# A change to a kernel

A Trainium2 kernel in raw Bass. Each change is traced through the code before it is run; then its result is given, and at the end why.

## The inputs

From the reference program:

~~~python
kernel_name = 'mk_flamingo_gated_d2_seqx_r4_d6b766'
~~~

The reference program's inputs, by name, type and shape:

~~~text
x: float32 [2, 1024, 256]
ctx_1024: float32 [2, 77, 256]
mask_BxS2_bk0: bool [2, 77]
g_xattn: float32 [2]
g_ffn: float32 [2]
L0_xattn_ln_x_g: float32 [256]
L0_xattn_ln_x_b: float32 [256]
L0_xattn_ln_l_g: float32 [256]
L0_xattn_ln_l_b: float32 [256]
L0_xattn_q_gamma: float32 [64]
L0_xattn_k_gamma: float32 [64]
L0_xattn_W_q: float32 [256, 256]
L0_xattn_W_kv: float32 [256, 512]
L0_xattn_W_out: float32 [256, 256]
L0_xattn_b_out: float32 [256]
L0_ffn_W_fc: float32 [1024, 256]
L0_ffn_W_proj: float32 [256, 1024]
L1_xattn_Wq: float32 [256, 1024]
L1_xattn_bq: float32 [1024]
L1_xattn_Wk: float32 [256, 1024]
L1_xattn_bk: float32 [1024]
L1_xattn_Wv: float32 [256, 1024]
L1_xattn_bv: float32 [1024]
L1_xattn_Wo: float32 [1024, 256]
L1_xattn_bo: float32 [256]
L1_xattn_ln_gamma: float32 [256]
L1_xattn_ln_beta: float32 [256]
L1_ffn_Wr: float32 [256, 8]
L1_ffn_br: float32 [8]
L1_ffn_ln_g: float32 [256]
L1_ffn_ln_b: float32 [256]
L1_ffn_W1: float32 [8, 256, 1024]
L1_ffn_b1: float32 [8, 1024]
L1_ffn_W2: float32 [8, 1024, 256]
L1_ffn_b2: float32 [8, 256]
~~~

## The kernel

This version passes the check below. Parts that the changes do not touch are left out, as marked.

~~~python
import itertools
from contextlib import ExitStack
import numpy as np
import concourse.bass as bass
from concourse import mybir
F32 = mybir.dt.float32
F32R = mybir.dt.float32r
U8 = mybir.dt.uint8
U32 = mybir.dt.uint32
I32 = mybir.dt.int32
ALU = mybir.AluOpType
ACT = mybir.ActivationFunctionType
AX = mybir.AxisListType
ds = bass.ds
P = 128
B, S, D = 2, 1024, 256
# ... lines 17 to 20 left out
NG = NT // GT
BG = NG // B
C = 77
H0, E0 = 4, 64
KEYS = S + C
KPAD = KEYS + 1
KT = S // P + 1
F = 1024
FC = F // P
H1 = 16
HK = H1 * C
# ... lines 32 to 39 left out
COLUMNS = dict(lnlg=KC, lnlb=KC, lnxg=KC, lnxb=KC, qgam=1, kgam=1, bk1=FC, bv1=FC, leg=KC, leb=KC, b1=E * FC)
# ... lines 41 to 44 left out
def spike_edges(steps=5, beta=0.9, threshold=1.0):
    f = np.float32
    def spikes(y):
        mem, count = f(0), 0
        for _ in range(steps):
# ... lines 50 to 77 left out
    def __init__(self, eng, sem, base=0):
        self.eng, self.sem, self.base, self.n = eng, sem, base, 0
# ... lines 80 to 87 left out
def layers_kernel(nc, t):
# ... lines 89 to 91 left out
    class Region:
        def __init__(self, at):
            self.at = at
        def take(self, name, shape, dt=F32):
            place = ExitStack()
            if self.at:
                place.enter_context(nc.sbuf_tensor(f"under_{name}", [P, self.at], F32))
            tensor = place.enter_context(nc.sbuf_tensor(name, shape, dt))
            place.close()
            self.at += 8 * -(-int(np.prod(shape[1:])) // 8)
            return tensor
    sem = lambda name: ctx.enter_context(nc.semaphore(name))
    PS = ctx.enter_context(nc.psum_tensor("PS", [P, 8, 512], F32))
    PSf = PS[:].rearrange("p k n -> p (k n)")
    XR = sb(ctx, "XR", [P, NT, ROW])
    X = XR[:, :, 0:D]
# ... lines 108 to 111 left out
    tg = sb(ctx, "tg", [P, 4])
    tg5 = sb(ctx, "tg5", [P, 1])
# ... lines 114 to 125 left out
    column = lambda name: cols[:, starts[name]:starts[name] + COLUMNS[name]]
    lnlg, lnlb, lnxg, lnxb, qgam, kgam, bk1, bv1, leg, leb = (column(n) for n in list(COLUMNS)[:-1])
    b1f = column("b1")
    LG = sb(ctx, "LG", [P, NT, E])
    upper = sb(ctx, "upper", [P, P])
    onesq = sb(ctx, "onesq", [P, P])
    iotas = sb(ctx, "iotas", [P, 3, SLOTS])
    iota_low = sb(ctx, "iota_low", [P, P])
    slot = sb(ctx, "slot", [P, NT], I32)
    source = sb(ctx, "source", [P, SLOTS], U32)
# ... lines 136 to 148 stand in the diff
    onecol = att.take("onecol", [P, 1])
    wqkv = att.take("wqkv", [P, KC, 3 * D])
    wout = att.take("wout", [P, H0, D])
    boutb = att.take("boutb", [P, D])
    masku = att.take("masku", [P, B, C], U8)
    ssum = att.take("ssum", [P, 2, 2 * H0])
    rms2 = att.take("rms2", [P, 2, 2 * H0])
    rrms = att.take("rrms", [P, 2, 2 * H0])
    rl = att.take("rl", [P, 2, 2, GT])
    project = Region(att.at)
    lnT = project.take("lnT", [P, KC, GN])
    sq = project.take("sq", [P, 2, 2 * D])
    qk2 = project.take("qk2", [P, 2, 2 * H0, 2, E0])
    assert project.at <= FOLD_TOP
    EB = 4
    EX = att.take("EX", [P, EB, 2, GN])
    sumP = att.take("sumP", [P, 2, GN])
    sumD = att.take("sumD", [P, 2, GN])
    OT = att.take("OT", [P, 2, GN])
    assert att.at <= TOP
    fold = Region(FOLD_LOW)
# ... lines 170 to 183 stand in the diff
    kc0 = fold.take("kc0", [33, B, HK], F32R)
    top = Region(TOP)
    wfcH = top.take("wfcH", [P, KC, F], F32R)
    wfcL = top.take("wfcL", [P, KC, F], F32R)
    wprojT = top.take("wprojT", [P, FC, D])
    wfc = top.take("wfc", [P, KC, F])
    ffn = Region(0)
    hT = ffn.take("hT", [P, FC, GN])
    zTH = ffn.take("zTH", [P, KC, GN], F32R)
    zTL = ffn.take("zTL", [P, KC, GN], F32R)
    relu = ffn.take("relu", [P, 2, GN])
    spikes = ffn.take("spikes", [P, GN])
    assert ffn.at <= CROSS_LOW
    middle = Region(MIDDLE)
# ... lines 198 to 201 left out
    assert middle.at <= TOP
    cross = Region(CROSS_LOW)
# ... lines 204 to 219 left out
    assert cross.at <= MIDDLE
    cross = Region(TOP)
# ... lines 222 to 224 left out
    assert cross.at <= TOP + 2 * KC * F
    cross = Region(TOP + 2 * KC * F)
    pcT = cross.take("pcT", [P, HC, P])
    x3T = cross.take("x3T", [P, 2, D])
    moe = Region(0)
    w2 = moe.take("w2", [P, E, FC, D])
    moe = Region(MIDDLE)
# ... lines 232 to 235 left out
    moe = Region(TOP)
# ... lines 237 to 249 left out
    (ctx_in, wts_in, vec_in, cols_in, wv_in, wo_in, wk_in, wqT_in, vwo_done, vwo_read, ffn_in, spilled,
     kw_in, vw_in, cross_in, w2_in, b2_in, rows_out) = sems(
         "ctx_in wts_in vec_in cols_in wv_in wo_in wk_in wqT_in vwo_done vwo_read ffn_in spilled "
         "kw_in vw_in cross_in w2_in b2_in rows_out")
    (ident_set, zero_set, ones_set, const_set, tanh_ready, gam_scaled,
     wout_scaled, lnb_scaled, waited_pool, waited_dve, dve_own, route_own) = sems(
         "ident_set zero_set ones_set const_set tanh_ready gam_scaled "
         "wout_scaled lnb_scaled waited_pool waited_dve dve_own route_own")
# ... lines 258 to 261 left out
    (rows_set, s_done, max_ready, shift_done, shift_ready, st_done, exp_done, pv_done, pool_summed,
     dve_summed, sum_done, rl_ready, ot_ready, proj_done, proj_added) = sems(
         "rows_set s_done max_ready shift_done shift_ready st_done exp_done pv_done pool_summed "
         "dve_summed sum_done rl_ready ot_ready proj_done proj_added")
    (fold_done, fold_read, zeroed, fold_high, wfc_split) = sems(
         "fold_done fold_read zeroed fold_high wfc_split")
# ... lines 268 to 285 left out
    x_in = [sem(f"x_in{k}") for k in range(NG)]
    vw_out = sem("vw_out")
    xe_in = [sem(f"xe_in{k}") for k in range(4)]
    out_rows = [sem(f"out_rows{k}") for k in range(2)]
    VECS = 4
# ... lines 291 to 293 left out
    PAIRS0 = BG * H0 // 2
    PP = PAIRS0 * B
    key_rows = lambda j: P if j < KT - 1 else C
    def dve_norm(dve, own, groups, context):
        for g in groups:
            dve.wait_ge(x_in[g], 16)
            for i in range(GT * g, GT * g + GT):
                own.add(dve.bn_stats(stats[:, i, :], X[:, i, :]))
# ... lines 302 to 311 left out
            if g == 2:
                dve.wait_ge(root_out, 2)
                own.add(dve.tensor_tensor(rstd[:, 0:GT], rs[:, 0, 0:GT], rs[:, 1, 0:GT], ALU.mult))
# ... lines 315 to 323 left out
        own.wait()
        dve.engine_nop().then_inc(stats_ready, 1)
    def normalized_twice(dve, own, var, once, twice):
        own.add(dve.tensor_tensor(twice, var, once, ALU.mult))
        own.wait()
        own.add(dve.tensor_tensor(twice, twice, once, ALU.mult))
        own.wait()
        dve.tensor_scalar(twice, twice, LN_EPS, None, ALU.add).then_inc(root_in, 1)
    def pool_norm(pool):
        pool.wait_ge(zero_set, 2)
# ... lines 334 to 339 stand in the diff
        root = minus_half[:, GT:NT + B]
        for ins in (lambda: pool.tensor_scalar(once, var, LN_EPS, None, ALU.add),
                    lambda: pool.tensor_tensor(once, once, root, ALU.pow),
                    lambda: pool.tensor_tensor(twice, var, once, ALU.mult),
                    lambda: pool.tensor_tensor(twice, twice, once, ALU.mult),
                    lambda: pool.tensor_scalar(twice, twice, LN_EPS, None, ALU.add),
                    lambda: pool.tensor_tensor(twice, twice, root, ALU.pow)):
            own.add(ins())
            own.wait()
        pool.tensor_tensor(rstd[:, GT:NT], rs[:, 0, GT:NT], rs[:, 1, GT:NT], ALU.mult).then_inc(rstd_ready, 1)
        pool.tensor_copy(rstd[:, NT:NT + B], rs[:, 0, NT:NT + B]).then_inc(rstd_ready, 1)
    def normalize(dve, b, u):
# ... lines 352 to 354 left out
        for s in range(GT if u < BG else 1):
            row = X[:, b * (S // P) + GT * u + s, :] if u < BG else ctxn[:, b, :]
            at = b * (S // P) + GT * u + s if u < BG else b + NT
            last = dve.tensor_scalar(Z[:, s, :], row, meanvar[:, at, 0:1], rstd[:, ds(at, 1)],
                                     ALU.subtract, ALU.mult)
        last.then_inc(z_ready, 1)
    def dve_project(dve, b):
        item = lambda i: b * ITEMS + i
        normalize(dve, b, 0)
        for i in range(ITEMS + 2):
            p = i % 2
            if i < ITEMS:
                dve.wait_ge(sq_ready, item(i) + 1)
                dve.tensor_reduce(ssum[:, p, :], sq[:, p, :].rearrange("p (h e) -> p h e", e=E0), AX.X, ALU.add) \
                   .then_inc(ssum_ready, 1)
                dve.wait_ge(ssum_ready, item(i) + 1)
                dve.tensor_scalar(rms2[:, p, :], ssum[:, p, :], 1.0 / E0, RMS_EPS ** 2, ALU.mult, ALU.max) \
                   .then_inc(rms_mean, 1)
            if i >= 2:
                j, s = i - 2, (i - 2) % GT
                dve.wait_ge(high_ready, item(j) + 1)
                if j < LAST:
                    low = QB[0:E0, j // GT, :, s * P:s * P + P]
                    dve.scalar_tensor_tensor(low, PS[0:E0, 6, :].rearrange("p (h n) -> p h n", h=H0), qgam[0:E0, :],
                                             low.bitcast(F32), ALU.mult, ALU.subtract)
                w = P if j < LAST else C + 1
                low = KB[E0:P, :, j * P:j * P + w]
                dve.scalar_tensor_tensor(low, PS[E0:P, 7, :].rearrange("p (h n) -> p h n", h=H0)[:, :, 0:w],
                                         kgam[E0:P, :], low.bitcast(F32), ALU.mult, ALU.subtract) \
                   .then_inc(low_ready, 1)
            if i < ITEMS:
                dve.wait_ge(rrms_ready, item(i) + 1)
                h = 2 * H0
                rows = PS[:, 2 + i % 3, :].rearrange("p (h e) -> p h e", e=E0)
                dve.tensor_tensor(qk2[:, p, :, :, :], rows.unsqueeze(2).to_broadcast([P, h, 2, E0]),
                                  rrms[:, p, :].unsqueeze(2).unsqueeze(3).to_broadcast([P, h, 2, E0]), ALU.mult) \
# ... lines 391 to 393 left out
    def act_project(act, b):
# ... lines 395 to 403 left out
        for i in range(ITEMS + 2):
            p = i % 2
            if i < ITEMS:
# ... lines 407 to 411 left out
                act.activation(V[:, i, :, :], PS[:, 5, 0:D].rearrange("p (h e) -> p h e", h=H0), ACT.Copy) \
# ... lines 413 to 417 left out
            if i >= 2:
                j, s = i - 2, (i - 2) % GT
                act.wait_ge(qkT_done, item(j) + 1)
                if j < LAST:
                    queries = PS[:, 6, :].rearrange("p (h n) -> p h n", h=H0)
                    act.activation(QB[:, j // GT, :, s * P:s * P + P], queries, ACT.Copy, scale=qgam[:, :])
                    act.activation(QA[0:E0, j // GT, :, s * P:s * P + P], queries[0:E0], ACT.Copy, scale=qgam[0:E0, :])
                w = P if j < LAST else C + 1
                act.activation(KB[:, :, j * P:j * P + w],
                               PS[:, 7, :].rearrange("p (h n) -> p h n", h=H0)[:, :, 0:w],
                               ACT.Copy, scale=kgam[:, :]).then_inc(high_ready, 1)
    def pool_project(pool, b):
        for i in range(ITEMS + 2):
            p = i % 2
            if i < ITEMS:
                pool.wait_ge(rms_mean, b * ITEMS + i + 1)
                pool.tensor_tensor(rrms[:, p, :], rms2[:, p, :], minus_half[:, 0:2 * H0], ALU.pow).then_inc(rrms_ready, 1)
            if i >= 2:
                j = i - 2
                w = P if j < LAST else C + 1
                pool.wait_ge(high_ready, b * ITEMS + j + 1)
                pool.tensor_copy(KA[0:E0, :, j * P:j * P + w], KB[0:E0, :, j * P:j * P + w].bitcast(F32)).then_inc(keys_ready, 1)
        for g in range(BG):
            wait_apart(pool, z_ready, UNITS * b + g + 1, waited_pool)
            for s in range(GT):
                row = X[:, b * (S // P) + GT * g + s, :]
                last = pool.tensor_tensor(row, row, boutb[:], ALU.add)
            last.then_inc(bias_added, 1)
    def pe_project(pe, b):
# ... lines 447 to 470 left out
        def turn_heads(i):
# ... lines 472 to 474 left out
            for h in range(0 if i < LAST else H0, 2 * H0):
                last = pe.transpose(PS[:, 6 + h // H0, (h % H0) * P:(h % H0) * P + P],
# ... lines 477 to 486 left out
    CHUNKS = ((0, 512), (512, 1024), (1024, KPAD))
    MAX_AT, ST_AT, PV_AT, OUT_AT = 0, 3, 5, 6
    POOL_CHUNKS = 6
# ... lines 490 to 493 left out
    def pe_attend(pe, b):
        n0 = PAIRS0 * b
        def row_scores(j, t, at):
            n, g, h, s = n0 + j, j // 2, heads_of(j)[t // GT], t % GT
            for k0, k1 in CHUNKS:
                last = pe.matmul(PS[:, at + k0 // 512, 0:k1 - k0], QA[0:MASKROW + 1, g, h, s * P:s * P + P],
                                 KA[0:MASKROW + 1, h, k0:k1], start=True, stop=True)
# ... lines 501 to 508 left out
        def key_scores(j, c):
            n, g, r = n0 + j, j // 2, key_rows(c)
            for i, h in enumerate(heads_of(j)):
# ... lines 512 to 516 left out
                pe.matmul(out, KA[0:SHIFT + GT, h, cols], QA[0:SHIFT + GT, g, h, :], start=True, stop=False)
                pe.matmul(out, KB[:, h, cols], QB[:, g, h, :], start=False, stop=True).then_inc(st_done, 1)
        def values(j, c):
# ... lines 520 to 523 left out
            for i, h in enumerate(heads_of(j)):
                last = pe.matmul(PS[i * E0:i * E0 + E0, PV_AT, :], V[0:r, c, h, :], EX[0:r, (KT * n + c) % EB, i, :],
                                 start=c == 0, stop=c == KT - 1)
            last.then_inc(pv_done, 1)
        def sums(j):
            n = n0 + j
            pe.wait_ge(dve_summed, 3 * n + 3)
            pe.wait_ge(shift_ready, 2 * min(n + 2, n0 + PAIRS0))
# ... lines 532 to 536 left out
        def project_out(j, half):
# ... lines 538 to 543 left out
            for s in (2 * half, 2 * half + 1):
                for i, h in enumerate(heads_of(j)):
                    lo = slice(i * E0, i * E0 + E0)
                    last = pe.matmul(PS[:, OUT_AT + i, s % 2 * D:s % 2 * D + D], OT[lo, n % 2, s * P:s * P + P],
                                     wout[lo, h, :], start=True, stop=True)
# ... lines 549 to 553 left out
        pe.wait_ge(rows_set, 8 + b + 1)
# ... lines 555 to 561 left out
        for j in range(PAIRS0):
            for c in range(KT):
                key_scores(j, c)
                if j + 1 < PAIRS0:
# ... lines 566 to 581 left out
        sums(PAIRS0 - 1)
        project_out(PAIRS0 - 1, 0)
        project_out(PAIRS0 - 1, 1)
    def dve_attend(dve, b):
        n0 = PAIRS0 * b
        def row_max(j, t, at):
            n = n0 + j
            dve.wait_ge(s_done, 2 * GT * n + t + 1)
            dve.tensor_reduce(NM[:, n % 2, t // GT, SHIFT + t % GT:SHIFT + t % GT + 1], PSf[:, 512 * at:512 * at + KEYS],
                              AX.X, ALU.max, negate=True).then_inc(max_ready, 1)
        def keep_shift(j, i):
# ... lines 593 to 595 left out
            dve.tensor_tensor(QA[SHIFT:SHIFT + GT, g, h, :].rearrange("p (s n) -> p s n", s=GT),
                              turned.unsqueeze(1).to_broadcast([GT, GT, P]), blocks[SHIFT:SHIFT + GT, :, :],
                              ALU.mult).then_inc(shift_ready, 1)
        def sum_first(j):
# ... lines 600 to 603 left out
            at = [(KT * n + c) % EB for c in (POOL_CHUNKS, POOL_CHUNKS + 1)]
            dve.tensor_tensor(sumD[:], EX[:, at[0], :, :], EX[:, at[1], :, :], ALU.add).then_inc(dve_summed, 1)
        def sum_rest(j):
# ... lines 607 to 609 left out
            dve.tensor_tensor(sumD[0:C], sumD[0:C], EX[0:C, (KT * n + KT - 1) % EB, :, :], ALU.add).then_inc(dve_summed, 1)
# ... lines 611 to 618 left out
        def add_out(j, half):
# ... lines 620 to 624 left out
            for i in range(2):
                for s in (2 * half, 2 * half + 1):
# ... lines 627 to 629 left out
                    row = X[:, b * (S // P) + GT * g + s, :]
                    dve.scalar_tensor_tensor(row, PS[:, OUT_AT + i, s % 2 * D:s % 2 * D + D], rl[:, n % 2, i, s:s + 1],
                                             row, ALU.mult, ALU.add).then_inc(proj_added, 1)
# ... lines 633 to 635 left out
                keep_shift(0, 0)
        keep_shift(0, 1)
        for j in range(PAIRS0):
            for c in range(KT):
                if j + 1 < PAIRS0 and c < 2 * GT:
                    row_max(j + 1, c, MAX_AT)
                if j + 1 < PAIRS0 and c == 5:
                    keep_shift(j + 1, 0)
                if j > 0 and c == 1:
                    reciprocals(j - 1)
                if j > 0 and c == 2:
# ... lines 647 to 657 stand in the diff
    def pool_attend(pool, b):
        for j in range(PAIRS0):
            n = PAIRS0 * b + j
            if n > 0:
                pool.wait_ge(dve_summed, 3 * n)
            for c in range(1, POOL_CHUNKS):
                pool.wait_ge(exp_done, 2 * (KT * n + c) + 2)
                before = EX[:, KT * n % EB, :, :] if c == 1 else sumP[:]
                if c > 1:
                    pool.wait_ge(pool_summed, pool_read(n, c - 1))
                pool.tensor_tensor(sumP[:], before, EX[:, (KT * n + c) % EB, :, :], ALU.add).then_inc(pool_summed, 1)
    def act_attend(act, b):
        n0 = PAIRS0 * b
# ... lines 671 to 687 left out
        for j in range(PAIRS0):
# ... lines 689 to 692 left out
        copy_out(PAIRS0 - 1)
    ctx_chunks = [(c0, min(c0 + P, HK)) for c0 in range(0, HK, P)]
    FOLD_BANKS, VWO_BANKS = [0, 1, 2, 3, 4], [5, 6, 7]
    def pe_fold(pe):
        bank, vw_bank = Ring(pe, fold_done, fold_read, FOLD_BANKS), Ring(pe, vwo_done, vwo_read, VWO_BANKS)
        def project_context(ring, w):
            for c in range(FC):
                k0 = ring.to_fill()
                for k in range(KC):
                    last = pe.matmul(PS[:, k0, 0:B * C], w[:, k, c * P:c * P + P],
                                     ctxT[:, k, :, :].rearrange("p b c -> p (b c)"), start=k == 0, stop=k == KC - 1)
                ring.filled(last)
        def values_times_wo(b, h):
            k0, c, lo = vw_bank.to_fill(), h // 2, slice(h % 2 * E0, h % 2 * E0 + E0)
            vw_bank.filled(pe.matmul(PS[0:C, k0, 0:D], valsT[lo, c, b, :], wo1[lo, c, :], start=True, stop=True))
# ... lines 708 to 717 left out
        for c in range(FC):
            rhs = keysT[:, c, :, :, :].rearrange("p b a c -> p (b a c)")
            pe.wait_ge(fold_read, c + 1)
            for k in range(KC):
                k0 = bank.to_fill()
                bank.filled(pe.matmul(PS[:, k0, 0:2 * B * C], wqT[:, c, k * P:k * P + P], rhs, start=True, stop=True))
            k0 = bank.to_fill()
            bank.filled(pe.matmul(PS[0:33, k0, 0:2 * B * C], bqz[:, c, :], rhs, start=True, stop=True))
# ... lines 726 to 728 left out
        pe.wait_ge(fold_read, FC + 3 * FC)
    def act_fold(act):
        vw_bank = Ring(act, vwo_done, vwo_read, VWO_BANKS)
        act.wait_ge(cols_in, 16)
        for c in range(FC):
            k0 = vw_bank.to_read()
            vw_bank.read(act.activation(valsT[:, c, :, :].rearrange("p b c -> p (b c)"), PS[:, k0, 0:B * C], ACT.Identity,
                                        bias=bv1[:, c:c + 1]))
        def copy_rows(b):
            for h in range(H1):
                k0 = vw_bank.to_read()
                vw_bank.read(act.activation(vwn[:, h, :], PS[0:C, k0, 0:D], ACT.Copy))
        copy_rows(0)
        for c in range(FC):
            at = slice(2 * C * c, 2 * C * c + 2 * C)
            for k in range(KC + 1):
                item = FC + 3 * c + k
                act.wait_ge(fold_done, item + 1)
                product = PS[:, FOLD_BANKS[item % len(FOLD_BANKS)], 0:2 * B * C].rearrange("p (b n) -> p b n", b=B)
                if k < KC:
                    act.activation(kwH0[:, k, :, at], product, ACT.Copy).then_inc(fold_high, 1)
                else:
                    act.activation(kc0[:, :, at], product[0:33], ACT.Copy).then_inc(fold_high, 1)
        act.wait_ge(vw_out, 16)
# ... lines 753 to 759 stand in the diff
            k0 = bank.to_read()
            for a in range(2):
                lo = slice(a * E0, a * E0 + E0)
                last = dve.tensor_scalar(keysT[lo, c, :, a, :], PS[lo, k0, 0:B * C].rearrange("p (b c) -> p b c", b=B),
                                         bk1[lo, c:c + 1], E0 ** -0.5, ALU.add, ALU.mult)
            bank.read(last)
        for c in range(FC):
            at = slice(2 * C * c, 2 * C * c + 2 * C)
            for k in range(KC):
                dve.wait_ge(fold_high, 3 * c + k + 1)
                k0 = bank.to_read()
                product = PS[:, k0, 0:2 * B * C].rearrange("p (b n) -> p b n", b=B)
                bank.read(dve.tensor_tensor(kwL0[:, k, :, at], product, kwH0[:, k, :, at].bitcast(F32), ALU.subtract))
            dve.wait_ge(fold_high, 3 * c + KC + 1)
            k0 = bank.to_read()
            sums = PS[:, k0, 0:2 * B * C].rearrange("p (b n) -> p b n", b=B)
            bank.read(dve.tensor_tensor(kc0[32:33, :, at], sums[32:33], kc0[32:33, :, at].bitcast(F32), ALU.subtract))
            if c % 2 == 1:
                dve_norm(dve, own, [c // 2], c == FC - 1)
    def sp_loads(sp):
        xv = t["x"].rearrange("b (t p) d -> p (b t) d", p=P)
        load_x = lambda g: sp.dma_start(X[:, GT * g:GT * g + GT, :], xv[:, GT * g:GT * g + GT, :]).then_inc(x_in[g], 16)
        sp.dma_start(ctxT[:], t["ctxT"]).then_inc(wv_in, 16)
        sp.dma_start(wv1[:], t["L1_xattn_Wv"].rearrange("(k p) n -> p k n", p=P)).then_inc(wv_in, 16)
        sp.dma_start(wo1[:], t["L1_xattn_Wo"].rearrange("(c p) n -> p c n", p=P)).then_inc(wo_in, 16)
# ... lines 785 to 787 left out
        for g in range(NG):
            load_x(g)
        sp.wait_ge(zero_set, 1)
        sp.dma_start(ctxn[0:C, :, :], t["ctx_1024"].rearrange("b c d -> c b d")).then_inc(ctx_in, 16)
        sp.dma_start(wqkv[:, :, 0:D], t["L0_xattn_W_q"].rearrange("(k p) n -> p k n", p=P)).then_inc(wts_in, 16)
        sp.dma_start(wqkv[:, :, D:3 * D], t["L0_xattn_W_kv"].rearrange("(k p) n -> p k n", p=P)).then_inc(wts_in, 16)
        for lo in (0, E0):
            sp.dma_start(wout[lo:lo + E0], t["L0_xattn_W_out"].rearrange("(h e) n -> e h n", e=E0)).then_inc(wts_in, 16)
    SPILLS = 4
    def sp_spill(sp):
        def rows_out_of(b):
            sp.wait_ge(vwo_read, FC + H1 * b + H1)
            sp.dma_start(t["vw_rows"][b].rearrange("(h c) n -> c h n", c=C), vwn[:]).then_inc(vw_out, 16)
        rows_out_of(0)
        sp.wait_ge(fold_read, FC + 3 * FC)
# ... lines 803 to 826 left out
    def pe_ffn(pe):
# ... lines 828 to 833 left out
        def group(g, last_group):
            pe.wait_ge(g_zT_ready, g + 1)
            pe.wait_ge(g_zT_low, g + 1)
            for c in range(FC):
                if c >= 2:
                    pe.wait_ge(relu_ready, FC * g + c - 1)
                products = [(w[:, k, c * P:c * P + P], z[:, k, :])
                            for w, z in ((wfcH, zTH), (wfcH, zTL), (wfcL, zTH)) for k in range(KC)]
                for i, (w, z) in enumerate(products):
                    last = pe.matmul(PS[:, 2 + c % 2, :], w, z, start=i == 0, stop=i == len(products) - 1)
# ... lines 844 to 848 left out
            for half in range(2):
                if half == 1:
                    pe.wait_ge(lif_done, 2 * g + 2)
                for s in range(2):
                    at = (2 * half + s) * P
                    for c in range(FC):
                        last = pe.matmul(PS[:, 4 + half, s * D:s * D + D], hT[:, c, at:at + P], wprojT[:, c, :],
# ... lines 856 to 861 left out
        with pe.Fori(0, NG - 1) as g:
            group(g, False)
        group(NG - 1, True)
    def act_ffn(act):
# ... lines 866 to 871 left out
            for c in range(FC):
                act.wait_ge(h_done, FC * g + c + 1)
                act.activation(relu[:, c % 2, :], PS[:, 2 + c % 2, :], ACT.Relu).then_inc(relu_ready, 1)
                if c == 0:
                    act.wait_ge(y_done, 2 * g + 1)
                act.wait_ge(relu_ready, FC * g + c + 1)
                act.activation(hT[:, c, :], relu[:, c % 2, :], ACT.Square).then_inc(h_ready, 1)
            if not last_group:
                copy_turned(g + 1)
        copy_turned(0)
# ... lines 882 to 894 stand in the diff
        wait_apart(dve, g_bn, g + 1, waited_dve)
# ... lines 896 to 901 stand in the diff
                                     ALU.subtract, ALU.mult)
        last.then_inc(g_z, 1)
    def dve_ffn(dve):
        def z_low(g):
            dve.wait_ge(g_zT_ready, g + 1)
            for k in range(KC):
                last = dve.tensor_tensor(zTL[:, k, :], PS[:, k, :], zTH[:, k, :].bitcast(F32), ALU.subtract)
            last.then_inc(g_zT_low, 1)
        def spike(g, halves=range(2)):
            for half in halves:
                dve.wait_ge(y_done, 2 * g + half + 2)
                dve.wait_ge(lif_done, 2 * g + half + 2)
                y = PS[:, 4 + half, :]
                dve.tensor_scalar(spikes[:], y, EDGES[0], None, ALU.is_gt).then_inc(lif_step, 1)
                for n, edge in enumerate(EDGES[1:]):
                    dve.wait_ge(lif_step, 5 * (2 * g + half) + n + 1)
                    last = dve.scalar_tensor_tensor(spikes[:], y, edge, spikes[:], ALU.is_gt, ALU.add)
                    last.then_inc(lif_step, 1)
                dve.wait_ge(lif_step, 5 * (2 * g + half) + 5)
# ... lines 921 to 927 stand in the diff
            ffn_norm(dve, g + 1)
            z_low(g + 1)
            spike(g)
        cross_norm(dve, 0)
        cross_norm(dve, 1)
        spike(NG - 1, [0])
        cross_z_low(dve, 0, 0)
        spike(NG - 1, [1])
    SCORES = [(c0, min(c0 + 512, HK)) for c0 in range(0, HK, 512)]
    TB = S // P
    PAIRS = TB // 2
    HEADS_A = 512 // C
    PARTS = [(0, HEADS_A), (HEADS_A, H1)]
    def pairs(eng, body):
        for b in range(B):
            for p in range(2):
                body(b, TB * b + p, p)
            with eng.Fori(1, PAIRS - 1) as i:
# ... lines 946 to 950 left out
    def pe_cross(pe):
# ... lines 952 to 1010 left out
        pe.wait_ge(relu_ready, FC * NG)
# ... lines 1012 to 1015 left out
        pe.wait_ge(lif_done, 2 * NG + 2)
# ... lines 1017 to 1022 left out
    def row_stats(dve, n, p):
        if exists(n - 2):
            dve.wait_ge(c_z, n - 1)
        dve.bn_stats(st1[:, 0, p, :], X[:, n, :]).then_inc(c_bn, 1)
        wait_apart(dve, c_bn, n + 1, waited_dve)
        dve.bn_aggr(mv1[:, 0, p, :], st1[:, 0, p, :]).then_inc(c_stats, 1)
    def normalize_rows(dve, n, p):
# ... lines 1030 to 1033 left out
        dve.tensor_scalar(zc[:, p, :], X[:, n, :], mv1[:, 0, p, 0:1], rs1[:, 0, p:p + 1],
                          ALU.subtract, ALU.mult).then_inc(c_z, 1)
# ... lines 1036 to 1043 left out
    by_head = lambda v, p, h0, h1: v[:, p, h0:h1].unsqueeze(2).to_broadcast([P, h1 - h0, C])
    def dve_cross(dve):
        def subtract_max(n, p, part):
            h0, h1 = PARTS[part]
            sc = PSf[:, 512 + h0 * C:512 + h1 * C].rearrange("p (h c) -> p h c", c=C)
            pr = pc[:, p, h0 * C:h1 * C].rearrange("p (h c) -> p h c", c=C)
            dve.wait_ge(sc_done, 2 * n + part + 1)
            dve.tensor_reduce(mx1[:, p, h0:h1], sc, AX.X, ALU.max).then_inc(c_max, 1)
            dve.wait_ge(c_max, 2 * n + part + 1)
            dve.tensor_tensor(pr, sc, by_head(mx1, p, h0, h1), ALU.subtract).then_inc(sc_read, 1)
        def divide_by_sum(n, p, part):
            h0, h1 = PARTS[part]
            pr = pc[:, p, h0 * C:h1 * C].rearrange("p (h c) -> p h c", c=C)
            dve.wait_ge(pexp_ready, 2 * n + part + 1)
            dve.tensor_reduce(sum1[:, p, h0:h1], pr, AX.X, ALU.add).then_inc(c_sum, 1)
            dve.wait_ge(c_sum, 4 * n + 2 * part + 1)
            dve.reciprocal(sum1[:, p, h0:h1], sum1[:, p, h0:h1]).then_inc(c_sum, 1)
            if part == 1:
                dve.wait_ge(c_sum, 4 * n + 2 * part + 2)
                dve.tensor_tensor(pr, pr, by_head(sum1, p, h0, h1), ALU.mult).then_inc(pnorm_ready, 1)
# ... lines 1064 to 1081 left out
        def add_norm(n, p):
            dve.wait_ge(r_rstd, n + 1)
            dve.tensor_scalar(resid[:, p, :], resid[:, p, :], mv1[:, 1, p, 0:1], rs1[:, 1, p:p + 1],
                              ALU.subtract, ALU.mult).then_inc(r_own, 1)
            dve.wait_ge(r_own, 2 * n + 1)
            dve.tensor_tensor(resid[:, p, :], resid[:, p, :], lngb[:], ALU.mult).then_inc(r_own, 1)
# ... lines 1088 to 1093 left out
            dve.tensor_tensor(x3[:, p, :], X[:, n, :], resid[:, p, :], ALU.add).then_inc(x3_ready, 1)
# ... lines 1095 to 1130 left out
    def act_cross(act):
# ... lines 1132 to 1136 left out
        def numerators(n, p, part):
            h0, h1 = PARTS[part]
            act.wait_ge(sc_read, 2 * n + part + 1)
            pr = pc[:, p, h0 * C:h1 * C]
# ... lines 1141 to 1166 left out
    def pool_cross(pool):
# ... lines 1168 to 1172 left out
        def add_biases(n, p):
# ... lines 1174 to 1177 left out
            pool.tensor_tensor(X[:, n, :], X[:, n, :], lnbb[:], ALU.add).then_inc(x_beta, 1)
# ... lines 1179 to 1182 left out
        def divide_first(n, p):
            h0, h1 = PARTS[0]
            pr = pc[:, p, h0 * C:h1 * C].rearrange("p (h c) -> p h c", c=C)
            pool.wait_ge(c_sum, 4 * n + 2)
            pool.tensor_tensor(pr, pr, by_head(sum1, p, h0, h1), ALU.mult).then_inc(pnorm_ready, 1)
        def keep_x3(n, p):
            wait_apart(pool, x3_ready, n + 1, waited_pool)
            pool.tensor_copy(X[:, n, :], x3[:, p, :]).then_inc(x3_copied, 1)
# ... lines 1191 to 1203 left out
        pool.wait_ge(tanh_ready, 1)
        pool.tensor_scalar(lngb[:], lngb[:], tg[:, 1:2], None, ALU.mult).then_inc(lnb_scaled, 1)
        pool.tensor_scalar(lnbb[:], lnbb[:], tg[:, 1:2], None, ALU.mult).then_inc(lnb_scaled, 1)
# ... lines 1207 to 1222 left out
    def pool_consts(pool):
        pool.iota(iota_low[:], pattern=[[1, P]], base=0, channel_multiplier=0,
                  allow_small_or_imprecise_dtypes=True).then_inc(const_set, 1)
        pool.memset(upper[:], 1.0).then_inc(const_set, 1)
        pool.memset(onesq[:], 1.0).then_inc(const_set, 1)
        pool.iota(iotas[:, 0, 0:E], pattern=[[1, E]], base=-E, channel_multiplier=0,
                  allow_small_or_imprecise_dtypes=True).then_inc(const_set, 1)
        pool.iota(iotas[:, 1, 0:SLOTS], pattern=[[1, SLOTS]], base=0, channel_multiplier=0,
                  allow_small_or_imprecise_dtypes=True).then_inc(const_set, 1)
        pool.iota(iotas[:, 2, 0:NT], pattern=[[P, NT]], base=1, channel_multiplier=1,
                  allow_small_or_imprecise_dtypes=True).then_inc(const_set, 1)
        pool.wait_ge(const_set, 6)
        pool.affine_select(out=upper[:], in_=upper[:], compare_op=ALU.is_gt, fill=0.0, base=0,
                           pattern=[[1, P]], channel_multiplier=-1).then_inc(const_set, 1)
    def pool_rows(pool):
        pool.wait_ge(rows_set, 4)
        pool.affine_select(out=blocks[:], in_=blocks[:], compare_op=ALU.not_equal, fill=1.0, base=-SHIFT,
# ... lines 1240 to 1245 stand in the diff
        pe.wait_ge(const_set, 7)
# ... lines 1247 to 1255 stand in the diff
            for n in range(half * (NT // 2), half * (NT // 2) + NT // 2):
# ... lines 1257 to 1262 stand in the diff
    def dve_route(dve):
        own = Count(dve, route_own)
        onehot, rank, total, ca, cb, slots_of = RT[:, 1], RT[:, 2], RT[:, 3], RT[:, 4], RT[:, 5], RT[:, 6]
        small = lambda k: RT[:, 7 + k // NT, k % NT, :]
        bc_t = lambda v: v.unsqueeze(1).to_broadcast([P, NT, E])
        bc_e = lambda v: v.unsqueeze(2).to_broadcast([P, NT, E])
        dve.wait_ge(const_set, 7)
        dve.wait_ge(lg_ready, NT + 1)
        once, twice = rs[:, 0, 0:NT], rs[:, 1, 0:NT]
        dve.wait_ge(x3_var, 2 * NT + 4)
# ... lines 1273 to 1276 left out
        own.add(dve.tensor_tensor(RT[:, 0], bc_t(small(0)), bc_e(meanvar[:, 0:NT, 0]), ALU.mult))
# ... lines 1278 to 1282 left out
        own.add(dve.tensor_tensor(LG[:], LG[:], bc_e(once), ALU.mult))
# ... lines 1284 to 1286 left out
        own.add(dve.tensor_reduce(rtn[:, 3, :], LG[:], AX.X, ALU.max))
# ... lines 1288 to 1291 left out
        own.add(dve.tensor_tensor(RT[:, 2], RT[:, 2], bc_t(iotas[:, 0, 0:E]), ALU.mult))
        own.wait()
        own.add(dve.tensor_reduce(rtn[:, 0, :], RT[:, 2], AX.X, ALU.min))
# ... lines 1295 to 1297 left out
        own.add(dve.tensor_reduce(rtn[:, 1, :], RT[:, 0], AX.X, ALU.add))
# ... lines 1299 to 1301 left out
        own.add(dve.tensor_scalar(XF[:, :, GATE], rtn[:, 1, :], tg[:, 3:4], None, ALU.mult))
        dve.wait_ge(root_out, 3)
        own.add(dve.tensor_tensor(XF[:, :, ROOT], twice, once, ALU.mult))
# ... lines 1305 to 1323 left out
        tiles, at, step = small(1), 2, 1
        total_tiles = tiles
        while step < E:
            nxt = small(at)
# ... lines 1328 to 1330 left out
            total_tiles, at, step = nxt, at + 1, 2 * step
        first_row = small(at)
# ... lines 1333 to 1335 left out
        own.add(dve.tensor_scalar(first_row, first_row, float(P), None, ALU.mult))
# ... lines 1337 to 1340 left out
        own.add(dve.tensor_tensor(slots_of, slots_of, onehot, ALU.mult))
        own.wait()
        own.add(dve.tensor_reduce(rtn[:, 2, :], slots_of, AX.X, ALU.add))
# ... lines 1344 to 1350 left out
        own.add(dve.scalar_tensor_tensor(rtn[:, 1, :], rtn[:, 0, :], -float(P), rtn[:, 2, :], ALU.mult, ALU.add))
# ... lines 1352 to 1363 left out
        own.add(dve.tensor_reduce(top[:, 0:4, :].rearrange("p a b -> p (a b)")[:, 0:SLOTS], ends, AX.X, ALU.add))
# ... lines 1365 to 1372 left out
        own.add(dve.tensor_scalar(hole[:], table[:, :, TOKEN], 0.0, NO_TOKEN, ALU.is_equal, ALU.mult))
        own.wait()
        dve.scalar_tensor_tensor(target[:], table[:, :, TOKEN], -1.0, hole[:], ALU.add, ALU.add).then_inc(source_ready, 1)
    def pool_route(pool):
# ... lines 1377 to 1380 left out
        for half in range(2):
            at_n = slice(half * h, half * h + h)
            pool.tensor_tensor(placed[:, at_n], high_oh[:, at_n].unsqueeze(3).to_broadcast([P, h, SLOTS, 4]),
                               XF[:, at_n].unsqueeze(2).to_broadcast([P, h, SLOTS, 4]), ALU.mult).then_inc(placed_half, 1)
    def sp_experts_loads(sp):
        sp.wait_ge(lif_done, 2 * NG + 2)
# ... lines 1387 to 1390 left out
        for n in range(NT):
            sp.wait_ge(x3_copied, n + 1)
            sp.dma_start(rows[n], X[:, n, :]).then_inc(rows_out, 16)
        sp.wait_ge(oh_ready, 2)
        sp.dma_start(b2[:], t["L1_ffn_b2"].rearrange("e d -> (e d)").partition_broadcast(P)).then_inc(b2_in, 16)
    def slot_tiles(eng, body):
        rounds = (SLOTS - 2) // 4
        with eng.Fori(0, rounds) as i:
            for u in range(4):
                body(4 * i + u, u, True, True)
        for n in range(4 * rounds, SLOTS):
            body(n, n % 4, n + 1 < SLOTS, n + 2 < SLOTS)
    def sp_experts(sp):
        def load_up(n, u):
            e = sp.value_load(expert_of[0:1, ds(n, 1)], min_val=0, max_val=E - 1)
            sp.dma_start(w1[:, u, :, :], t["L1_ffn_W1"][ds(e, 1)].rearrange("a (k p) f -> p (a k) f", p=P)).then_inc(w1_in[u], 16)
        def load(n, u):
# ... lines 1408 to 1414 stand in the diff
            for u in range(4):
                load(4 * i + u, u)
        for n in range(4 * rounds, SLOTS):
            load(n, n % 4)
    of_buffer = lambda n, u: 4 * n + (16 - 4 * u)
    of_parity = lambda n, p: 8 * n + (16 - 8 * p)
    def dve_experts(dve):
        fields = table[:].rearrange("p s f -> p (s f)")
        def norm(n, u):
            p = u % 2
            dve.wait_ge(xe_in[u], of_buffer(n, u))
            dve.tensor_scalar(ze[:, p, :], xe[:, u, :], fields[:, ds(4 * n + MEAN, 1)], fields[:, ds(4 * n + ROOT, 1)],
                              ALU.subtract, ALU.mult).then_inc(e_z, 1)
# ... lines 1428 to 1436 left out
        def finish(n, u):
# ... lines 1438 to 1443 left out
            dve.scalar_tensor_tensor(oe[:, p, :], oe[:, p, :], fields[:, ds(4 * n + GATE, 1)], xe[:, u, :],
                                     ALU.mult, ALU.add).then_inc(oe_ready, 1)
# ... lines 1446 to 1522 left out
    def pool_experts(pool):
        def gather(n):
            if n >= 4:
                pool.wait_ge(oe_ready, n + 1)
            pool.indirect_dma_start(xe[:, n % 4, :], None, t["rows"],
                                    bass.IndirectOffsetOnAxis(ap=source[:, n:n + 1], axis=0)).then_inc(xe_in[n % 4], 16)
# ... lines 1529 to 1546 left out
    def _(sp):
# ... lines 1548 to 1550 left out
        sp_cross(sp)
        sp_experts_loads(sp)
        sp_experts(sp)
    @block.gpsimd
    def _(pool):
        pool.memset(ctxn[:], 0.0).then_inc(zero_set, 1)
        pool.memset(ident[:], 0.0).then_inc(ident_set, 1)
        pool.memset(NM[:].bitcast(F32), 0.0).then_inc(rows_set, 1)
        pool.memset(blocks[:], 0.0).then_inc(rows_set, 1)
        pool.memset(onecol[:], 1.0)
        pool.memset(minus_half[:], -0.5).then_inc(zero_set, 1)
# ... lines 1562 to 1590 stand in the diff
    @block.scalar
    def _(act):
        act.dma_start(cols[:], t["cols"]).then_inc(cols_in, 16)
        act.dma_start(gates[:, 0:2], t["g_xattn"].partition_broadcast(P)).then_inc(vec_in, 16)
        act.dma_start(gates[:, 2:4], t["g_ffn"].partition_broadcast(P)).then_inc(vec_in, 16)
        act.dma_start(boutb[:], t["L0_xattn_b_out"].partition_broadcast(P)).then_inc(vec_in, 16)
        act.dma_start(masku[MASKROW:MASKROW + 1], t["mask_BxS2_bk0"].rearrange("(a b) c -> a b c", a=1)).then_inc(vec_in, 16)
        act.wait_ge(vec_in, 16 * VECS)
        act.activation(tg[:], gates[:], ACT.Tanh).then_inc(tanh_ready, 1)
        act_fold(act)
        act.wait_ge(gam_scaled, 1)
# ... lines 1602 to 1612 left out
    def _(pe):
        pe_fold(pe)
        pe.wait_ge(ident_set, 2)
        pe.wait_ge(wts_in, 64)
        pe.wait_ge(ones_set, 3)
        for b in range(B):
            pe_project(pe, b)
            pe_attend(pe, b)
        pe_ffn(pe)
        pe_cross(pe)
        pe_route(pe)
# ... lines 1624 to 1632 stand in the diff
        dve.memset(ones33[:].bitcast(F32), 0.0).then_inc(ones_set, 1)
        dve.wait_ge(ones_set, 1)
        dve.memset(ones33[0:1, :].bitcast(F32), 1.0).then_inc(ones_set, 1)
        dve.memset(ones33[32:33, :].bitcast(F32), 1.0).then_inc(ones_set, 1)
        dve.memset(rsg[:, 0:1], 0.0).then_inc(lif_done, 2)
        dve.memset(rsg[:, 1:2], 0.0).then_inc(y_done, 1)
        dve.memset(rsg[:, 2:3], 0.0).then_inc(oe_ready, 4)
        dve.memset(rsg[:, 3:4], 0.0).then_inc(g2_done, 1)
# ... lines 1641 to 1646 stand in the diff
                              ALU.subtract, ALU.mult).then_inc(rows_set, 1)
            dve_project(dve, b)
            dve_attend(dve, b)
        dve.wait_ge(wout_scaled, 3)
        dve_ffn(dve)
        dve_cross(dve)
        dve_route(dve)
        dve_experts(dve)
    ctx.close()
def build(nc, shapes):
    t = {}
# ... lines 1658 to 1667 left out
def laid_out(inputs):
# ... lines 1669 to 1672 left out
    parts = dict(lnlg=columns(g("L0_xattn_ln_l_g")), lnlb=columns(g("L0_xattn_ln_l_b")), lnxg=columns(g("L0_xattn_ln_x_g")),
                 lnxb=columns(g("L0_xattn_ln_x_b")), qgam=gamma(g("L0_xattn_q_gamma")), kgam=gamma(g("L0_xattn_k_gamma")),
# ... lines 1675 to 1678 left out
    return dict(inputs, cols=np.concatenate([parts[n] for n in COLUMNS], axis=1), bqz=bqz,
                ctxT=np.asarray(g("ctx_1024")).transpose(2, 0, 1).reshape(KC, P, B, C).transpose(1, 0, 2, 3),
# ... lines 1681 to 1694 left out
~~~

## The check

Each version is built for the chip and then run in the instruction-level simulator with its race detector on. The run must end, and the outputs must be finite and agree with the reference within bounds. A version can fail by a data race, a semaphore race, a deadlock, NaN or inf, wrong values, a read of memory that it has not written, or a refusal by the build. The simulator fills memory that was never written with NaN and refuses most reads of bytes that still belong to an earlier tile.

## Change 1, to the kernel above

~~~diff
--- before.py
+++ after.py
@@ -136,13 +136,15 @@
     target = sb(ctx, "target", [P, SLOTS], U32)
     expert_of = sb(ctx, "expert_of", [P, SLOTS], I32)
     scratch = sb(ctx, "scratch", [P, 8])
-    FOLD_LOW, FOLD_TOP, TOP, MIDDLE, CROSS_LOW = 0, 28704, 36904, 19456, 16384
+    FOLD_TOP, TOP, MIDDLE, CROSS_LOW = 27520, 36904, 19456, 16384
     att = Region(0)
     QA = att.take("QA", [P, BG, H0, GN], F32R)
+    KA = att.take("KA", [P, H0, KPAD], F32R)
+    FOLD_LOW = att.at
     QB = att.take("QB", [P, BG, H0, GN], F32R)
-    KA = att.take("KA", [P, H0, KPAD], F32R)
     KB = att.take("KB", [P, H0, KPAD], F32R)
     V = att.take("V", [P, KT, H0, E0])
+    FOLD_LOW_END = att.at
     NM = att.take("NM", [P, 2, 2, SHIFT + GT], F32R)
     identr = att.take("identr", [P, P], F32R)
     blocks = att.take("blocks", [P, GT, P])
@@ -170,14 +172,13 @@
     wv1 = fold.take("wv1", [P, KC, F])
     wk1 = fold.take("wk1", [P, KC, F])
     wqT = fold.take("wqT", [P, FC, D])
+    wo1 = fold.take("wo1", [P, FC, D])
+    keysT = fold.take("keysT", [P, FC, B, 2, C])
+    assert fold.at <= FOLD_LOW_END
+    fold = Region(FOLD_TOP)
     valsT = fold.take("valsT", [P, FC, B, C])
     ctxT = fold.take("ctxT", [P, KC, B, C])
     bqz = fold.take("bqz", [P, FC, 33])
-    fold = Region(8192)
-    keysT = fold.take("keysT", [P, FC, B, 2, C])
-    fold = Region(12600)
-    wo1 = fold.take("wo1", [P, FC, D])
-    fold = Region(FOLD_TOP)
     vwn = fold.take("vwn", [C, H1, D])
     kwH0 = fold.take("kwH0", [P, KC, B, HK], F32R)
     kwL0 = fold.take("kwL0", [P, KC, B, HK], F32R)
@@ -334,6 +335,12 @@
         for i in range(2):
             pool.wait_ge(root_in, i + 1)
             pool.tensor_tensor(rs[:, i, 0:GT], rs[:, i, 0:GT], minus_half[:, 0:GT], ALU.pow).then_inc(root_out, 1)
+        pool.wait_ge(wts_in, 64)
+        pool.wait_ge(tanh_ready, 1)
+        pool.tensor_scalar(wout[:], wout[:], tg[:, 0:1], None, ALU.mult).then_inc(wout_scaled, 1)
+        pool.tensor_scalar(boutb[:], boutb[:], tg[:, 0:1], None, ALU.mult).then_inc(wout_scaled, 1)
+        pool.tensor_scalar(tg5[:], tg[:, 2:3], 0.2, None, ALU.mult).then_inc(wout_scaled, 1)
+        pool.wait_ge(wout_scaled, 3)
         own = Count(pool, pool_own)
         pool.wait_ge(stats_ready, 1)
         var, once, twice = meanvar[:, GT:NT + B, 1], rs[:, 0, GT:NT + B], rs[:, 1, GT:NT + B]
@@ -647,11 +654,15 @@
                     add_out(j - 1, 0)
                 if j > 0 and c == 4:
                     add_out(j - 1, 1)
+                if b == B - 1 and j == PAIRS0 - 1 and c == 5:
+                    ffn_stats(dve, 0)
                 if c == KT - 2:
                     sum_first(j)
                 if j + 1 < PAIRS0 and c == KT - 1:
                     keep_shift(j + 1, 1)
             sum_rest(j)
+        if b == B - 1:
+            ffn_z(dve, 0)
         reciprocals(PAIRS0 - 1)
         add_out(PAIRS0 - 1, 0)
         add_out(PAIRS0 - 1, 1)
@@ -753,7 +764,6 @@
         copy_rows(1)
     def dve_fold(dve):
         bank, own = Ring(dve, fold_done, fold_read, FOLD_BANKS), Count(dve, dve_own)
-        dve.memset(keysT[:].rearrange("p c b a n -> p (c b a n)"), 0.0).then_inc(zeroed, 1)
         dve.wait_ge(cols_in, 16)
         dve.wait_ge(zeroed, 1)
         for c in range(FC):
@@ -882,13 +892,16 @@
         with act.Fori(0, NG - 1) as g:
             group(g, False)
         group(NG - 1, True)
-    def pool_ffn(pool):
-        with pool.Fori(0, NG) as g:
+    def pool_ffn(pool, g0, g1):
+        with pool.Fori(g0, g1) as g:
             wait_apart(pool, g_stats, g + 1, waited_pool)
             pool.tensor_scalar(rsg[:], mvg[:, :, 1], LN_EPS, None, ALU.add).then_inc(rsg_var, 1)
             pool.wait_ge(rsg_var, g + 1)
             pool.tensor_tensor(rsg[:], rsg[:], minus_half[:, 0:GT], ALU.pow).then_inc(g_rstd, 1)
     def ffn_norm(dve, g):
+        ffn_stats(dve, g)
+        ffn_z(dve, g)
+    def ffn_stats(dve, g):
         for s in range(GT):
             last = dve.bn_stats(stg[:, s, :], X[:, GT * g + s, :])
         last.then_inc(g_bn, 1)
@@ -896,6 +909,7 @@
         for s in range(GT):
             last = dve.bn_aggr(mvg[:, s, :], stg[:, s, :])
         last.then_inc(g_stats, 1)
+    def ffn_z(dve, g):
         dve.wait_ge(g_rstd, g + 1)
         for s in range(GT):
             last = dve.tensor_scalar(Z[:, s, :], X[:, GT * g + s, :], mvg[:, s, 0:1], rsg[:, s:s + 1],
@@ -921,7 +935,6 @@
                 x2 = X[:, ds(GT * g + 2 * half, 2), :]
                 dve.scalar_tensor_tensor(x2, spikes[:].rearrange("p (s d) -> p s d", d=D), tg5[:], x2,
                                          ALU.mult, ALU.add).then_inc(lif_done, 1)
-        ffn_norm(dve, 0)
         z_low(0)
         with dve.Fori(0, NG - 1) as g:
             dve.wait_ge(g_zT, g + 1)
@@ -1240,6 +1253,9 @@
                            pattern=[[-1, GT], [0, P]], channel_multiplier=1).then_inc(rows_set, 1)
         pool.tensor_copy(identr[:], ident[:]).then_inc(rows_set, 1)
     flat = lambda v: v.rearrange("p t e -> p (t e)")
+    def keep_busy(pe, products):
+        for _ in range(products):
+            pe.matmul(PS[:, 4, 0:D], onesq[:], X[:, 0, :], start=True, stop=True)
     def pe_route(pe):
         pe.wait_ge(x3T_ready, NT)
         pe.wait_ge(sc_read, 2 * NT)
@@ -1247,9 +1263,11 @@
         for k in range(KC):
             last = pe.matmul(PS[:, 2, 0:E], onesq[:], wr[:, k, :], start=k == 0, stop=k == KC - 1)
         last.then_inc(wr_summed, 1)
+        keep_busy(pe, 8)
         pe.wait_ge(oh_ready, 2)
         pe.matmul(PS[:, 0, 0:NT * E], upper[:], flat(RT[:, 1]), start=True, stop=True)
         pe.matmul(PS[:, 1, 0:NT * E], onesq[:], flat(RT[:, 1]), start=True, stop=True).then_inc(rank_done, 1)
+        keep_busy(pe, 12)
         for half in range(2):
             pe.wait_ge(low_half, 1 + half)
             pe.wait_ge(placed_half, 1 + half)
@@ -1257,6 +1275,7 @@
                 last = pe.matmul(PS[:, 3, 0:SLOTS * 4], low_oh[:, n, :], placed[:, n, :, :].rearrange("p s f -> p (s f)"),
                                  start=n == 0, stop=n == NT - 1)
         last.then_inc(table_done, 1)
+        keep_busy(pe, 10)
     def act_route(act):
         act.wait_ge(oh_ready, 1)
         act.activation(RT[:, 0], RT[:, 0], ACT.Exp).then_inc(gexp_ready, 1)
@@ -1408,7 +1427,9 @@
             sp.wait_ge(g1_done, 2 * n - 6)
             load_up(n, u)
         sp.wait_ge(expert_ready, 1)
-        for n in range(4):
+        load_up(0, 0)
+        sp.wait_ge(xe_in[0], 16)
+        for n in range(1, 4):
             load_up(n, n)
         rounds = (SLOTS - 2) // 4
         with sp.Fori(1, rounds) as i:
@@ -1562,29 +1583,22 @@
         pool.wait_ge(ident_set, 1)
         pool.affine_select(out=ident[:], in_=ident[:], compare_op=ALU.not_equal, fill=1.0, base=0,
                            pattern=[[-1, P]], channel_multiplier=1).then_inc(ident_set, 1)
+        pool.memset(QA[:].bitcast(F32), 0.0).then_inc(rows_set, 1)
+        pool.memset(KA[:].bitcast(F32), 0.0).then_inc(rows_set, 1)
+        pool_rows(pool)
+        pool_consts(pool)
         pool_norm(pool)
-        pool_consts(pool)
-        pool.wait_ge(wts_in, 64)
-        pool.wait_ge(tanh_ready, 1)
-        pool.tensor_scalar(wout[:], wout[:], tg[:, 0:1], None, ALU.mult).then_inc(wout_scaled, 1)
-        pool.tensor_scalar(boutb[:], boutb[:], tg[:, 0:1], None, ALU.mult).then_inc(wout_scaled, 1)
-        pool.tensor_scalar(tg5[:], tg[:, 2:3], 0.2, None, ALU.mult).then_inc(wout_scaled, 1)
-        pool.wait_ge(wout_scaled, 3)
-        pool.wait_ge(fold_read, FC)
-        pool.memset(QA[E0:P].bitcast(F32), 0.0).then_inc(rows_set, 1)
-        pool.wait_ge(fold_read, FC + 3 * FC)
-        pool.memset(KA[E0:P].bitcast(F32), 0.0).then_inc(rows_set, 1)
-        pool_rows(pool)
         pool_project(pool, 0)
         pool_attend(pool, 0)
         pool_project(pool, 1)
         pool_wfc(pool)
         pool_attend(pool, 1)
+        pool_ffn(pool, 0, 1)
         pool.wait_ge(proj_added, 2 * GT * PP)
         pool_refill(pool)
         for p in range(2):
             pool.dma_start(t["mark"][p], iota_low[0:1, 0:P]).then_inc(out_rows[p], 16)
-        pool_ffn(pool)
+        pool_ffn(pool, 1, NG)
         pool_cross(pool)
         pool_route(pool)
         pool_experts(pool)
@@ -1624,9 +1638,7 @@
         pe_experts(pe)
     @block.vector
     def _(dve):
-        dve_fold(dve)
-        dve.wait_ge(vec_in, 16 * VECS)
-        dve.tensor_scalar(qgam[:], qgam[:], E0 ** -0.5, None, ALU.mult).then_inc(gam_scaled, 1)
+        dve.memset(keysT[:].rearrange("p c b a n -> p (c b a n)"), 0.0).then_inc(zeroed, 1)
         dve.wait_ge(rows_set, 4)
         dve.memset(QA[MASKROW:MASKROW + 1].bitcast(F32), 1.0).then_inc(rows_set, 1)
         dve.memset(KA[SHIFT:SHIFT + GT].bitcast(F32), 1.0).then_inc(rows_set, 1)
@@ -1641,6 +1653,9 @@
         dve.memset(scratch[:, 1:2], 0.0).then_inc(lg_ready, 1)
         dve.memset(scratch[:, 2:3], 0.0).then_inc(x3_stats, 1)
         dve.memset(scratch[:, 3:4], 0.0).then_inc(x3_var, 4)
+        dve_fold(dve)
+        dve.wait_ge(vec_in, 16 * VECS)
+        dve.tensor_scalar(qgam[:], qgam[:], E0 ** -0.5, None, ALU.mult).then_inc(gam_scaled, 1)
         for b in range(B):
             dve.tensor_scalar(KA[MASKROW:MASKROW + 1, :, S:S + C],
                               masku[MASKROW:MASKROW + 1, b, :].unsqueeze(1).to_broadcast([1, H0, C]), 1.0, MASKED,
~~~

### Trace

Step 1. Hunks in order.
- Layout: KA moves before QB, FOLD_LOW becomes the end of KA, and FOLD_TOP drops to 27520. wo1 and keysT join the low fold; valsT, ctxT and bqz go to the top fold.
- pool_norm gains the wout, boutb and tg5 scalings (wts_in, tanh_ready, wout_scaled).
- dve_attend gains ffn_stats(0) at b=1, j=3, c=5, and ffn_z(0) before the last reciprocals.
- The keysT memset moves out of dve_fold to the head of the vector block.
- pool_ffn takes bounds; ffn_norm splits in two; dve_ffn loses its ffn_norm(0).
- pe_route gains keep_busy matmuls into PS bank 4 from onesq and X[:, 0, :].
- sp_experts waits xe_in[0] >= 16 between load_up(0) and load_up(1).
- The gpsimd and vector blocks are reordered: full QA and KA memsets first, dve_fold after the row memsets.

Step 2. Low addresses, in 4-byte words per partition. QA is 2*4*512 = 4096, so 0–4096. KPAD is 1102, so KA is 4408 words, 4096–8504. QB is 8504–12600, KB 12600–17008, V adds 9*256 = 2304 to reach 19312. The low fold is wv1 8504–10552, wk1 to 12600, wqT to 14648, wo1 to 16696, and keysT (8*2*2*77 = 2464) to 19160. The assert against 19312 holds. Nothing in the low fold touches QA, KA or NM.

Step 3. High addresses. valsT 1232 gives 27520–28752, ctxT 312 to 29064, bqz 264 to 29328, vwn 4096 to 33424, kwH0 4928 to 38352, kwL0 to 43280, kc0 2464 to 45744. The old end was 28704+4096+4928+4928+2464 = 45120, so growth is 624 words, about 2.4 KiB. The total with the sb tensors cannot be formed, because lines are left out; w1's four buffers, if they sit at TOP, would alone reach 45096 with xe, ze and oe still to place.

Step 4. Does the attention part now hit live fold data? sumP, sumD and OT lie near 27500–30570 if SHIFT is about 96. They meet valsT, ctxT, bqz and part of vwn. The first three are read only by PE in pe_fold, which precedes every PE projection, so exps and sums come later. vwn's overlap is smaller than before, when it started at 28704. QB, KB and V overlay wv1, wk1, wqT, wo1 and keysT; their writers follow qkT_done or the value matmuls, issued after pe_fold, and MATMULs complete in order by the Trainium skill's TensorE page.

wfc at 43048–45096 now meets the last 232 words of kwL0 besides kc0. The spill waits that guard it are left out; a wait for all SPILLS covers both.

Step 5. Early memsets. `pool.memset(QA[:]...)` and `pool.memset(KA[:]...)` raise rows_set to 4 after NM and blocks. DVE waits `rows_set, 4`, so it writes MASKROW and the SHIFT rows only after all four. pool_rows waits 4 as well, and no other increment can precede 4. The removed waits on fold_read guarded bytes shared with the fold, which Step 2 shows are no longer shared.

Could ACT write QA[0:E0] before the memset ends? ACT needs qkT_done, thus z_ready, thus DVE past `rows_set, 4`. Pool's later write of KA[0:E0] follows pool_rows' wait. Ordered. The PE target 9 is four memsets, two from pool_rows, two from DVE and one mask row.

Step 6. The moved keysT memset. `then_inc(zeroed, 1)` now sits at the head, and dve_fold still has `dve.wait_ge(zeroed, 1)`. vec_in is still waited before the masku read. ones33, rsg and scratch are memset before the fold now; scratch is an sb tensor. ones33 must outlive attention and is in no printed region. rsg's placement is left out, and no printed region holds it.

Step 7. pool_norm. The order is zero_set 2, root_in 1 and 2, then wts_in 64 and tanh_ready. DVE's wait for root_out 2 at g == 2 is served before the new waits. wts_in comes from SP after zero_set 1 and tanh_ready from ACT before act_fold, so neither depends on the later Pool work. boutb is covered because tanh waits vec_in 64. wout and boutb lie between NM and the project region, clear of both folds. pool_project's read of boutb follows `wout_scaled, 3`.

Step 8. ffn_stats(0) reads X tiles 0–3, batch 0. In batch 1 all add_out and bias writes hit tiles 8–15. Batch 0's last add_out must precede; DVE has since waited on later proj_added-dependent and PE results. It closes as far as the printed lines go.

Deadlock question: ffn_z(0) waits g_rstd 1, from pool_ffn(0, 1), which follows pool_attend(1). Its last pair n = 7 waits dve_summed 21 (pairs 0–6) and exp_done through c = 5. DVE emits the loop's work and sum_rest(3) before ffn_z, and add_out(2) at c = 2 and 4 frees PE's project_out. Pool therefore reaches g_stats 1 without the postponed reciprocals. No cycle.

Second pool call: g = 1, 2, 3 with targets g + 1 = 2, 3, 4. rsg for g = 1 is written after g_stats 2, which DVE raises after ffn_z(0) read rsg.

Step 9. g_z 1 now rises before reciprocals(3) and add_out(3). PE may thus transpose Z into banks 0 and 1 (z_low reads PS[:, k]) while DVE still reads the last sums, unless a left-out wait holds it. The bank of sums is left out: bank 2 needs only 78 score columns, leaving room, but the lines do not show it. The h matmuls into banks 2 and 3 wait g_zT_low, raised by DVE after add_out, so a sum in bank 2 is safe; a sum in bank 0 or 1 could collide unless a left-out wait holds PE's transposes. This stays open.

zTH 4096–5120 now overlays KA instead of QB; ACT writes it after PE's transposes, which follow every KA matmul.

Step 10. keep_busy. onesq is covered by `pe.wait_ge(const_set, 7)`. X[:, 0, :] was last written by keep_x3(0) on Pool. x3 has two buffers, so a later x3 write must follow x3_copied for tile 0, and x3T_ready NT follows that; the exact wait is left out. The shape is 256 fp32 columns, half a bank. Other bank 4 readers in cross should precede x3_ready or x3T_ready, but their banks are left out. The route's printed banks are 0–3, and later bank 4 use on PE is in order.

Step 11. xe_in[0] 16 comes from gather(0), which needs the slot table and rows, both fed by SP work issued earlier in sp_experts_loads. w1 is not needed for a gather. gather(4) waits oe_ready, so 16 has one source. No hang.

Step 12. No printed line yields a fault. The riskiest access is a possible early transpose of Z by PE into banks 0 and 1 against the postponed reciprocals; z_low's place after add_out closes it for banks 2 and 3, while the sum bank and any wait before the transposes are unseen. Bank 4 in keep_busy ranks next, also resting partly on unseen lines. The forecast is a pass, with a data race the main alternative.

Verdict before the run: it passes the check (chance of passing: 70 in 100).

### Result

The version passed the check. It also gave the right result on a Trainium2 chip.

## Why change 1 passed

A near version failed with a data race:

~~~text
RaceCondition: Serialization hazard (Pool instruction with Q7 core 4 writing SBUF partitions 64-79 then Pool instruction with Q7 core 0 writing SBUF partitions 64-79): the earlier instruction is Pool instruction #12 and engine Pool is only synchronized with Pool instructions through #6 when the current instruction issues; two Q7 cores both reading, or both writing, the same 16 SBUF partitions at the same time can corrupt data and hang the Pool engine (seen on trn2 hardware). Make the Pool engine wait for the earlier instruction's completion before it issues the current one.
Earlier instruction:
[cut]
~~~

From that version to this one:

~~~diff
--- before.py
+++ after.py
@@ -1584,6 +1584,6 @@
         pool.affine_select(out=ident[:], in_=ident[:], compare_op=ALU.not_equal, fill=1.0, base=0,
                            pattern=[[-1, P]], channel_multiplier=1).then_inc(ident_set, 1)
-        pool.memset(QA[E0:P].bitcast(F32), 0.0).then_inc(rows_set, 1)
-        pool.memset(KA[E0:P].bitcast(F32), 0.0).then_inc(rows_set, 1)
+        pool.memset(QA[:].bitcast(F32), 0.0).then_inc(rows_set, 1)
+        pool.memset(KA[:].bitcast(F32), 0.0).then_inc(rows_set, 1)
         pool_rows(pool)
         pool_consts(pool)
~~~

The place most likely to break is the pair of early Pool memsets. `pool.memset(QA[:].bitcast(F32), 0.0)` now issues right after the `affine_select` on `ident[:]`, with no wait on it. By the settled rule, Q7 cores count from the operand's start partition. Every printed Pool compute operand there starts at partition 0, so each core keeps its own 16 partitions, and the QA and KA memsets, which share no bytes with the Pool instructions before them, need no wait.

The near version wrote `QA[E0:P]` and `KA[E0:P]`, starting at 64. Core 0 then writes 64-79, which core 4 writes in an instruction starting at 0. That is the pair in the message: earlier instruction #12, Pool synchronized only through #6. #12 is likely the `affine_select`, and #6 likely the `ident` memset covered by `pool.wait_ge(ident_set, 1)`; the message text is cut.

The old kernel used the same half-tile memsets safely because `pool.wait_ge(wout_scaled, 3)` stood before them, and `pool_rows` waits `rows_set, 4` after them. The change moved the scalings and that wait into `pool_norm`, behind the memsets.

The full width is harmless to data: the new layout puts QA and KA clear of the fold tensors, and the DVE row writes wait `rows_set, 4`.

The trace in hindsight. The forecast was right. One reason is false: step 11 says SP work feeds both the rows and the slot table, but the printed lines build the table with the matmuls of `pe_route` and the ops of `dve_route`; only the rows come from the stores in `sp_experts_loads`. Its conclusion of no hang stands. The layout sums recount: the low fold ends at 19160 under 19312, and growth is 624 words.

Steps 2 and 5 decided the early memsets' memory and semaphore order. Step 5 never asked which Q7 core writes which partitions, though the start partition moved from `E0` to 0 and the separating wait moved away. Step 12 so ranked the bank 0 and 1 doubt first and passed over the risk that broke the near version.

Steps 3, 4, 6, 8, 9 and 10 leaned partly on left-out lines. The pass settles, for the checker, the space total, the sums bank in step 9 and bank 4 in step 10; the passing version has no such fault.

To carry over. When Pool instructions are moved or lose a wait between them, compare the start partitions of their operands: different starts can put different Q7 cores on the same partitions, and where both read or both write there a completion wait or an explicit drain is needed, while equal starts in instructions like these memsets keep each core on its own and avoid this hazard, though not a race on shared bytes.
